# Routed MLP: per-group scatters, rescheduled gathers and residual add, and a paced start of the weight stream

A Trainium2 kernel in raw Bass, reviewed for correctness before it was run.

## The reference

~~~python
import numpy as np
import jax
import jax.numpy as jnp
def _softmax(x, axis=-1):
    return jax.nn.softmax(x, axis=axis)
def _gelu(x):
    return jax.nn.gelu(x, approximate=True)
def _silu(x):
    return jax.nn.silu(x)
def _sigmoid(x):
    return jax.nn.sigmoid(x)
def _layernorm(x, axis=-1, eps=1e-05):
    m = jnp.mean(x, axis=axis, keepdims=True)
    v = jnp.var(x, axis=axis, keepdims=True)
    return (x - m) / jnp.sqrt(v + eps)
def _scatter_add(tgt, idx, src, axis=0):
    return tgt.at[idx].add(src)
def _segment_sum(src, seg, n):
    return jax.ops.segment_sum(src, seg, n)
kernel_name = 'mk_flamingo_gated_d2_seqx_r2_5686af'
def setup_inputs(seed: int=0):
    np.random.seed(seed)
    _w = jnp.asarray
    def _rec_inputs():
        import jax
        import jax.numpy as jnp
        _rk = jax.random.key(seed)
        x = -0.0002928 + 1 * jax.random.normal(jax.random.fold_in(_rk, 1), (4, 1024, 512), jnp.float32)
        _lenS = 1024 - jax.random.randint(jax.random.fold_in(_rk, 7), (4,), 0, max(1, 1024 // 4) + 1, jnp.int32)
        _lenS2 = 64 - jax.random.randint(jax.random.fold_in(_rk, 8), (4,), 0, max(1, 64 // 4) + 1, jnp.int32)
        _ctx_1024P = jax.random.normal(jax.random.fold_in(_rk, 11), (4, 16, 512), jnp.float32)
        _ctx_1024c = jax.random.dirichlet(jax.random.fold_in(_rk, 511), 0.3 * jnp.ones((16,), jnp.float32), (4, 64))
        _ctx_1024t = jnp.einsum('bsk,bkd->bsd', _ctx_1024c, _ctx_1024P)
        _ctx_1024t = _ctx_1024t * jax.lax.rsqrt(jnp.mean(jnp.square(_ctx_1024t)) + 1e-12) * 0.953939
        ctx_1024 = -1.39393e-06 + 0.999914 * (_ctx_1024t + 0.3 * jax.random.normal(jax.random.fold_in(_rk, 611), (4, 64, 512), jnp.float32))
        _g = jax.random.normal(jax.random.fold_in(_rk, 9001), (2, 2), jnp.float32)
        _g = jnp.sign(_g) * jnp.maximum(jnp.abs(_g), 1.0) + (_g == 0) * 1.0
        g_xattn = _g[0]
        g_ffn = _g[1]
        return (x, ctx_1024, g_xattn, g_ffn)
    x, ctx_1024, g_xattn, g_ffn = _rec_inputs()
    def _L0_xattn_setup():
        import jax, jax.numpy as jnp
        import numpy as np
        B, S, D, H = (2, 1024, 512, 16)
        HD = D // H
        SCALE = HD ** (-0.5)
        NEG = -1000000000.0
        key = jax.random.key(seed)
        ks = jax.random.split(key, 7)
        w_std = 1.0 / np.sqrt(D)
        return {'query': jax.random.normal(ks[0], (B, S, D), dtype=jnp.float32), 'key': jax.random.normal(ks[1], (B, S, D), dtype=jnp.float32), 'value': jax.random.normal(ks[2], (B, S, D), dtype=jnp.float32), 'Wq': jax.random.normal(ks[3], (D, D), dtype=jnp.float32) * w_std, 'Wk': jax.random.normal(ks[4], (D, D), dtype=jnp.float32) * w_std, 'Wv': jax.random.normal(ks[5], (D, D), dtype=jnp.float32) * w_std, 'Wo': jax.random.normal(ks[6], (D, D), dtype=jnp.float32) * w_std}
    _L0_xattn_all = _L0_xattn_setup()
    _L0_xattn_in = {k: v for k, v in _L0_xattn_all.items() if k in ('Wq', 'Wk', 'Wv', 'Wo')}
    del _L0_xattn_all
    def _L0_ffn_setup():
        import jax, jax.numpy as jnp
        import numpy as np
        D_MODEL = 512
        HIDDEN = 2048
        N_ROUTING = 2
        key = jax.random.key(seed)
        ks = jax.random.split(key, 10)
        s = 0.02
        x = jax.random.normal(ks[0], (4, 2048, D_MODEL), dtype=jnp.float32)
        gate_w = jax.random.normal(ks[1], (N_ROUTING, D_MODEL), dtype=jnp.float32) * s
        w1 = jax.random.normal(ks[2], (N_ROUTING, D_MODEL, HIDDEN), dtype=jnp.float32) * s
        b1 = jax.random.normal(ks[3], (N_ROUTING, HIDDEN), dtype=jnp.float32) * s
        w2 = jax.random.normal(ks[4], (N_ROUTING, HIDDEN, D_MODEL), dtype=jnp.float32) * s
        b2 = jax.random.normal(ks[5], (N_ROUTING, D_MODEL), dtype=jnp.float32) * s
        sw1 = jax.random.normal(ks[6], (D_MODEL, HIDDEN), dtype=jnp.float32) * s
        sb1 = jax.random.normal(ks[7], (HIDDEN,), dtype=jnp.float32) * s
        sw2 = jax.random.normal(ks[8], (HIDDEN, D_MODEL), dtype=jnp.float32) * s
        sb2 = jax.random.normal(ks[9], (D_MODEL,), dtype=jnp.float32) * s
        return {'x': x, 'gate_w': gate_w, 'w1': w1, 'b1': b1, 'w2': w2, 'b2': b2, 'sw1': sw1, 'sb1': sb1, 'sw2': sw2, 'sb2': sb2}
    _L0_ffn_all = _L0_ffn_setup()
    _L0_ffn_in = {k: v for k, v in _L0_ffn_all.items() if k in ('gate_w', 'w1', 'b1', 'w2', 'b2', 'sw1', 'sb1', 'sw2', 'sb2')}
    del _L0_ffn_all
    def _L1_xattn_setup():
        import jax, jax.numpy as jnp
        import numpy as np
        HIDDEN = 512
        NUM_HEADS = 16
        HEAD_DIM = HIDDEN // NUM_HEADS
        key = jax.random.key(seed)
        ks = jax.random.split(key, 10)
        B, T, S = (2, 1024, 1024)
        sc = 1.0 / np.sqrt(HIDDEN)
        inp = {'tgt': jax.random.normal(ks[0], (B, T, HIDDEN), jnp.float32), 'src': jax.random.normal(ks[1], (B, S, HIDDEN), jnp.float32), 'Wq': jax.random.normal(ks[2], (NUM_HEADS, HIDDEN, HEAD_DIM), jnp.float32) * sc, 'bq': jnp.zeros((NUM_HEADS, HEAD_DIM), jnp.float32), 'Wk': jax.random.normal(ks[3], (NUM_HEADS, HIDDEN, HEAD_DIM), jnp.float32) * sc, 'bk': jnp.zeros((NUM_HEADS, HEAD_DIM), jnp.float32), 'Wv': jax.random.normal(ks[4], (NUM_HEADS, HIDDEN, HEAD_DIM), jnp.float32) * sc, 'bv': jnp.zeros((NUM_HEADS, HEAD_DIM), jnp.float32), 'Wo': jax.random.normal(ks[5], (HIDDEN, HIDDEN), jnp.float32) * sc, 'bo': jnp.zeros((HIDDEN,), jnp.float32)}
        return inp
    _L1_xattn_all = _L1_xattn_setup()
    _L1_xattn_in = {k: v for k, v in _L1_xattn_all.items() if k in ('Wq', 'bq', 'Wk', 'bk', 'Wv', 'bv', 'Wo', 'bo')}
    del _L1_xattn_all
    def _L1_ffn_setup():
        import jax, jax.numpy as jnp
        import numpy as np
        S, B, D, H, DH = (2048, 8, 512, 16, 64)
        def _forward(x, Wg, Wq, bq, Wkv, bkv, Wo, bo, ln_g, ln_b):
            s_len, bsz, d_model = x.shape
            n_head, _, d_head = Wq.shape
            cap = s_len // n_head
            scale = 1.0 / d_head ** 0.5
            h = jnp.transpose(x, (1, 0, 2))
            t = h
            probs = jax.nn.softmax(h @ Wg, axis=-1)
            scores = jnp.transpose(probs, (0, 2, 1))
            _, idx = jax.lax.top_k(scores, cap)
            idx = jnp.sort(idx, axis=-1)
            hg = jnp.take_along_axis(h[:, None, :, :], idx[..., None], axis=2)
            hg = jnp.transpose(hg, (1, 0, 2, 3))
            q = jnp.einsum('hbcd,hde->hbce', hg, Wq) + bq[:, None, None, :]
            kv = jnp.einsum('hbcd,hde->hbce', hg, Wkv) + bkv[:, None, None, :]
            k, v = jnp.split(kv, 2, axis=-1)
            att = jnp.einsum('hbid,hbjd->hbij', q, k) * scale
            p = jax.nn.softmax(att, axis=1)
            av = jnp.einsum('hbij,hbjd->hbid', p, v)
            ao = jnp.einsum('hbid,hde->hbie', av, Wo) + bo
            tok = jnp.transpose(idx, (1, 0, 2))
            b_ids = jnp.arange(bsz)[None, :, None]
            outs = jnp.zeros_like(t).at[b_ids, tok].add(ao)
            y = t + outs
            mu = jnp.mean(y, axis=-1, keepdims=True)
            var = jnp.var(y, axis=-1, keepdims=True)
            yn = (y - mu) * jax.lax.rsqrt(var + 1e-05) * ln_g + ln_b
            return jnp.transpose(yn, (1, 0, 2))
        key = jax.random.key(seed)
        ks = jax.random.split(key, 6)
        s = 0.02
        return {'x': jax.random.normal(ks[0], (S, B, D), jnp.float32), 'attn_mask': jnp.zeros((S, S), jnp.bool_), 'Wg': jax.random.normal(ks[1], (D, H), jnp.float32) * s, 'Wq': jax.random.normal(ks[2], (H, D, DH), jnp.float32) * s, 'bq': jnp.zeros((H, DH), jnp.float32), 'Wkv': jax.random.normal(ks[3], (H, D, 2 * DH), jnp.float32) * s, 'bkv': jnp.zeros((H, 2 * DH), jnp.float32), 'Wo': jax.random.normal(ks[4], (H, DH, D), jnp.float32) * s, 'bo': jnp.zeros((D,), jnp.float32), 'ln_g': jnp.ones((D,), jnp.float32), 'ln_b': jnp.zeros((D,), jnp.float32)}
    _L1_ffn_all = _L1_ffn_setup()
    _L1_ffn_in = {k: v for k, v in _L1_ffn_all.items() if k in ('attn_mask', 'Wg', 'Wq', 'bq', 'Wkv', 'bkv', 'Wo', 'bo', 'ln_g', 'ln_b')}
    del _L1_ffn_all
    return {'x': x, 'ctx_1024': ctx_1024, 'g_xattn': g_xattn, 'g_ffn': g_ffn, 'L0_xattn_Wq': _L0_xattn_in['Wq'], 'L0_xattn_Wk': _L0_xattn_in['Wk'], 'L0_xattn_Wv': _L0_xattn_in['Wv'], 'L0_xattn_Wo': _L0_xattn_in['Wo'], 'L0_ffn_gate_w': _L0_ffn_in['gate_w'], 'L0_ffn_w1': _L0_ffn_in['w1'], 'L0_ffn_b1': _L0_ffn_in['b1'], 'L0_ffn_w2': _L0_ffn_in['w2'], 'L0_ffn_b2': _L0_ffn_in['b2'], 'L0_ffn_sw1': _L0_ffn_in['sw1'], 'L0_ffn_sb1': _L0_ffn_in['sb1'], 'L0_ffn_sw2': _L0_ffn_in['sw2'], 'L0_ffn_sb2': _L0_ffn_in['sb2'], 'L1_xattn_Wq': _L1_xattn_in['Wq'], 'L1_xattn_bq': _L1_xattn_in['bq'], 'L1_xattn_Wk': _L1_xattn_in['Wk'], 'L1_xattn_bk': _L1_xattn_in['bk'], 'L1_xattn_Wv': _L1_xattn_in['Wv'], 'L1_xattn_bv': _L1_xattn_in['bv'], 'L1_xattn_Wo': _L1_xattn_in['Wo'], 'L1_xattn_bo': _L1_xattn_in['bo'], 'L1_ffn_attn_mask': _L1_ffn_in['attn_mask'], 'L1_ffn_Wg': _L1_ffn_in['Wg'], 'L1_ffn_Wq': _L1_ffn_in['Wq'], 'L1_ffn_bq': _L1_ffn_in['bq'], 'L1_ffn_Wkv': _L1_ffn_in['Wkv'], 'L1_ffn_bkv': _L1_ffn_in['bkv'], 'L1_ffn_Wo': _L1_ffn_in['Wo'], 'L1_ffn_bo': _L1_ffn_in['bo'], 'L1_ffn_ln_g': _L1_ffn_in['ln_g'], 'L1_ffn_ln_b': _L1_ffn_in['ln_b']}
def reference(x, ctx_1024, g_xattn, g_ffn, L0_xattn_Wq, L0_xattn_Wk, L0_xattn_Wv, L0_xattn_Wo, L0_ffn_gate_w, L0_ffn_w1, L0_ffn_b1, L0_ffn_w2, L0_ffn_b2, L0_ffn_sw1, L0_ffn_sb1, L0_ffn_sw2, L0_ffn_sb2, L1_xattn_Wq, L1_xattn_bq, L1_xattn_Wk, L1_xattn_bk, L1_xattn_Wv, L1_xattn_bv, L1_xattn_Wo, L1_xattn_bo, L1_ffn_attn_mask, L1_ffn_Wg, L1_ffn_Wq, L1_ffn_bq, L1_ffn_Wkv, L1_ffn_bkv, L1_ffn_Wo, L1_ffn_bo, L1_ffn_ln_g, L1_ffn_ln_b):
    import jax
    import jax.numpy as jnp
    def _L0_xattn_ref(query, key, value, Wq, Wk, Wv, Wo):
        import jax, jax.numpy as jnp
        import numpy as np
        B, S, D, H = (2, 1024, 512, 16)
        HD = D // H
        SCALE = HD ** (-0.5)
        NEG = -1000000000.0
        b, sq, d = query.shape
        sk = key.shape[1]
        q = (query @ Wq.T).reshape(b, sq, H, HD).transpose(0, 2, 1, 3)
        k = (key @ Wk.T).reshape(b, sk, H, HD).transpose(0, 2, 1, 3)
        v = (value @ Wv.T).reshape(b, sk, H, HD).transpose(0, 2, 1, 3)
        scores = jnp.einsum('bhqd,bhkd->bhqk', q, k) * SCALE
        causal = jnp.arange(sq)[:, None] >= jnp.arange(sk)[None, :]
        scores = jnp.where(causal[None, None], scores, NEG)
        attn = jax.nn.softmax(scores, axis=-1)
        out = jnp.einsum('bhqk,bhkd->bhqd', attn, v)
        out = out.transpose(0, 2, 1, 3).reshape(b, sq, d)
        return out @ Wo.T
    def _L0_ffn_ref(x, gate_w, w1, b1, w2, b2, sw1, sb1, sw2, sb2):
        import jax, jax.numpy as jnp
        import numpy as np
        D_MODEL = 512
        HIDDEN = 2048
        N_ROUTING = 2
        B, S, D = x.shape
        xf = x.reshape(-1, D)
        gate_scores = xf @ gate_w.T
        gate_probs = jax.nn.softmax(gate_scores, axis=-1)
        top1 = jnp.argmax(gate_probs, axis=-1)
        one_hot = jax.nn.one_hot(top1, N_ROUTING, dtype=xf.dtype)
        masked = xf[None, :, :] * one_hot.T[:, :, None]
        h = jax.nn.relu(jnp.einsum('end,edh->enh', masked, w1) + b1[:, None, :])
        expert_out = jnp.einsum('enh,ehd->end', h, w2) + b2[:, None, :]
        routing_output = expert_out.sum(axis=0)
        shared = jax.nn.relu(xf @ sw1 + sb1) @ sw2 + sb2
        return (routing_output + shared).reshape(B, S, D)
    def _L1_xattn_ref(tgt, src, Wq, bq, Wk, bk, Wv, bv, Wo, bo):
        import jax, jax.numpy as jnp
        import numpy as np
        HIDDEN = 512
        NUM_HEADS = 16
        HEAD_DIM = HIDDEN // NUM_HEADS
        q = jnp.einsum('btd,hdk->bhtk', tgt, Wq) + bq[None, :, None, :]
        k = jnp.einsum('bsd,hdk->bhsk', src, Wk) + bk[None, :, None, :]
        v = jnp.einsum('bsd,hdk->bhsk', src, Wv) + bv[None, :, None, :]
        scale = 1.0 / jnp.sqrt(jnp.asarray(HEAD_DIM, q.dtype))
        scores = jnp.einsum('bhtk,bhsk->bhts', q, k) * scale
        weights = jax.nn.softmax(scores, axis=-1)
        out = jnp.einsum('bhts,bhsk->bhtk', weights, v)
        B, H, T, Dh = out.shape
        h = out.transpose(0, 2, 1, 3).reshape(B, T, H * Dh)
        return h @ Wo + bo
    def _L1_ffn_ref(x, attn_mask, Wg, Wq, bq, Wkv, bkv, Wo, bo, ln_g, ln_b):
        import jax, jax.numpy as jnp
        import numpy as np
        S, B, D, H, DH = (2048, 8, 512, 16, 64)
        def _forward(x, Wg, Wq, bq, Wkv, bkv, Wo, bo, ln_g, ln_b):
            s_len, bsz, d_model = x.shape
            n_head, _, d_head = Wq.shape
            cap = s_len // n_head
            scale = 1.0 / d_head ** 0.5
            h = jnp.transpose(x, (1, 0, 2))
            t = h
            probs = jax.nn.softmax(h @ Wg, axis=-1)
            scores = jnp.transpose(probs, (0, 2, 1))
            _, idx = jax.lax.top_k(scores, cap)
            idx = jnp.sort(idx, axis=-1)
            hg = jnp.take_along_axis(h[:, None, :, :], idx[..., None], axis=2)
            hg = jnp.transpose(hg, (1, 0, 2, 3))
            q = jnp.einsum('hbcd,hde->hbce', hg, Wq) + bq[:, None, None, :]
            kv = jnp.einsum('hbcd,hde->hbce', hg, Wkv) + bkv[:, None, None, :]
            k, v = jnp.split(kv, 2, axis=-1)
            att = jnp.einsum('hbid,hbjd->hbij', q, k) * scale
            p = jax.nn.softmax(att, axis=1)
            av = jnp.einsum('hbij,hbjd->hbid', p, v)
            ao = jnp.einsum('hbid,hde->hbie', av, Wo) + bo
            tok = jnp.transpose(idx, (1, 0, 2))
            b_ids = jnp.arange(bsz)[None, :, None]
            outs = jnp.zeros_like(t).at[b_ids, tok].add(ao)
            y = t + outs
            mu = jnp.mean(y, axis=-1, keepdims=True)
            var = jnp.var(y, axis=-1, keepdims=True)
            yn = (y - mu) * jax.lax.rsqrt(var + 1e-05) * ln_g + ln_b
            return jnp.transpose(yn, (1, 0, 2))
        return _forward(x, Wg, Wq, bq, Wkv, bkv, Wo, bo, ln_g, ln_b)
    x = x + jnp.tanh(g_xattn[0]) * _L0_xattn_ref(_layernorm(x, axis=-1), ctx_1024, ctx_1024, L0_xattn_Wq, L0_xattn_Wk, L0_xattn_Wv, L0_xattn_Wo)
    x = x + jnp.tanh(g_ffn[0]) * _L0_ffn_ref(_layernorm(x, axis=-1), L0_ffn_gate_w, L0_ffn_w1, L0_ffn_b1, L0_ffn_w2, L0_ffn_b2, L0_ffn_sw1, L0_ffn_sb1, L0_ffn_sw2, L0_ffn_sb2)
    x = x + jnp.tanh(g_xattn[1]) * _L1_xattn_ref(_layernorm(x, axis=-1), ctx_1024, L1_xattn_Wq, L1_xattn_bq, L1_xattn_Wk, L1_xattn_bk, L1_xattn_Wv, L1_xattn_bv, L1_xattn_Wo, L1_xattn_bo)
    x = x + jnp.tanh(g_ffn[1]) * _L1_ffn_ref(_layernorm(x, axis=-1), L1_ffn_attn_mask, L1_ffn_Wg, L1_ffn_Wq, L1_ffn_bq, L1_ffn_Wkv, L1_ffn_bkv, L1_ffn_Wo, L1_ffn_bo, L1_ffn_ln_g, L1_ffn_ln_b)
    return x
_drawn_inputs = setup_inputs
def setup_inputs(seed=0):
    import zlib
    import numpy as np
    out = dict(_drawn_inputs(seed))
    spreads = {'g_ffn': (-1.0, 0.2),
     'L1_xattn_bq': (0.0, 0.516),
     'L1_xattn_bk': (0.0, 0.8),
     'L1_xattn_bv': (0.0, 0.1),
     'L1_xattn_bo': (0.0, 0.1),
     'L1_ffn_bq': (0.0, 0.1),
     'L1_ffn_bkv': (0.0, 0.1),
     'L1_ffn_bo': (0.0, 0.1),
     'L1_ffn_ln_g': (1.0, 0.2),
     'L1_ffn_ln_b': (0.0, 0.1)}
    factors = {'L0_ffn_b1': 5.523, 'L0_ffn_b2': 3.111, 'L0_ffn_sb1': 7.534, 'L0_ffn_sb2': 4.58}
    for name, (base, spread) in spreads.items():
        noise = np.random.default_rng([zlib.crc32(name.encode()), seed]).standard_normal(out[name].shape)
        drawn = base * np.exp(spread * noise) if base else spread * noise
        out[name] = jnp.asarray(drawn.astype(out[name].dtype))
    for name, factor in factors.items():
        out[name] = (out[name] * factor).astype(out[name].dtype)
    return out
~~~

## The kernel before

This version passed the check below.

Parts that the change does not touch are left out, as marked.

~~~python
from contextlib import ExitStack
import concourse.bass as bass
from concourse import mybir
F32 = mybir.dt.float32
F32R = mybir.dt.float32r
I32 = mybir.dt.int32
ALU = mybir.AluOpType
ACT = mybir.ActivationFunctionType
AX = mybir.AxisListType
P = 128
BATCH, SEQ, D = 4, 1024, 512
KEYS = 64
HEADS, HD = 16, 32
HIDDEN = 2048
TOK = BATCH * SEQ
TILE = 512
SUB = TILE // P
KC = D // P
NT = TOK // TILE
TPB = SEQ // TILE
CH = HIDDEN // P
WCOL = 2 * D + 1
HALF = TILE // 2
LIST = TOK + HALF
GROUPS = TOK // P
SCALE = HD ** -0.5
NEG = -1e9
EPS = 1e-5
def allocators(nc, ctx, prefix):
# ... lines 30 to 34 left out
    def sb(name, shape, dt=F32):
        return ctx.enter_context(nc.sbuf_tensor(prefix + name, shape, dt))
    def ps(name, cols=512):
        return ctx.enter_context(nc.psum_tensor(prefix + name, [P, cols], F32))
    def sem(name):
        sems.append(nc.alloc_semaphore(prefix + name))
# ... lines 41 to 51 left out
def context(nc, ctx_t, wk, wv, bk, bv, k_out, v_out, order, spare_rows):
    with ExitStack() as ctx:
# ... lines 54 to 70 left out
        WEIGHTS = [(l, n) for l in range(2) for n in range(2)]
        USES = KC + 2
        block = ctx.enter_context(nc.Block())
        @block.sync
        def _(sp):
# ... lines 76 to 87 left out
            for l in range(2):
                sp.wait_ge(k_built, KC * (l + 1))
                sp.dma_start(k_out[l].rearrange("p h g n -> p (h g n)"),
                             k_all[:, l].bitcast(F32).rearrange("p h g n -> p (h g n)")).then_inc(stored, 16)
                for b in range(2):
                    sp.wait_ge(v_built, 2 * l + b + 1)
                    sp.dma_start(v_out[l, b].rearrange("p h n -> p (h n)"),
                                 v_all[:, l, b].bitcast(F32).rearrange("p h n -> p (h n)")).then_inc(stored, 16)
            sp.wait_ge(stored, 96)
            sp.wait_ge(filled, 16 + 16 * len(spare_rows))
        @block.gpsimd
# ... lines 99 to 172 left out
def attention(nc, layer, x_in, x_out, wq, wo, bq, gates, k_dram, v_dram, row_dram):
# ... lines 174 to 176 left out
    with ExitStack() as ctx:
# ... lines 178 to 224 left out
        QT, TURN, PV, XT, OUT = "qt", "turn", "pv", "xt", "out"
        FULL_STEP = [(QT, 0), (QT, 1), (TURN, 0), (TURN, 1), (QT, 2), (TURN, 2), (TURN, 3), (PV, 0),
                     (QT, 3), (TURN, 4), (TURN, 5), (PV, 1), (TURN, 6), (TURN, 7), (PV, 2),
                     (XT, 0), (XT, 1), (PV, 3), (XT, 2), (XT, 3), (OUT, 0), (OUT, 1), (OUT, 2), (OUT, 3)]
        NO_XT_STEP = [use for use in FULL_STEP if use[0] != XT]
        LAST_STEP = [use for use in NO_XT_STEP if use[0] != QT]
        OPENING = [(XT, i) for i in range(4)] + [(QT, i) for i in range(4)] + [(XT, i) for i in range(4)]
        N_OPEN, N_STEP = len(OPENING), len(FULL_STEP)
        N_OUT = SUB
        SCORES = {(PV, 2): 0, (PV, 3): 1, (OUT, 0): 2, (OUT, 2): 3}
        EXPONENT = {(PV, 3): 0, (OUT, 0): 1, (OUT, 2): 2}
        SUM = {(PV, 3): 0, (OUT, 0): 1, (OUT, 2): 2}
        STATS = {(QT, 0): 0, (QT, 1): 1, (TURN, 1): 2, (QT, 2): 3}
        NORM = {(TURN, 6): 0, (TURN, 7): 1, (PV, 2): 2, (XT, 0): 3}
        LAST_NORM = {(TURN, 2): 0, (TURN, 3): 1, (PV, 0): 2, (TURN, 4): 3}
        PEELED = 2
        LOOP_END = NT - 2
# ... lines 242 to 263 left out
        ALL_USES = N_OPEN + N_STEP * LOOP_END + len(NO_XT_STEP) + len(LAST_STEP)
# ... lines 265 to 280 left out
        def _(sp):
            sp.dma_start(x[:, 0], xv[0]).then_inc(x_loaded[0], 16)
            sp.dma_start(res[:, 0], wq.rearrange("(k p) n -> p k n", p=P)).then_inc(w_in[0], 16)
            sp.dma_start(x[:, 1], xv[1]).then_inc(x_loaded[1], 16)
            sp.dma_start(gate_in[:, :], gates.to_broadcast([P, 4])).then_inc(small_in, 16)
            sp.dma_start(bias_q[:, :], bq).then_inc(small_in, 16)
            if final:
                for r in range(3):
                    sp.dma_start(rows[:, r, :], row_dram[r:r + 1, :].to_broadcast([P, D])).then_inc(small_in, 16)
            sp.dma_start(res[:, 1], wo.rearrange("(k p) n -> p k n", p=P)).then_inc(w_in[1], 16)
            sp.wait_ge(cleared, 2)
            load_k(sp, 0)
            load_v(sp, 0)
            for t in range(2):
                sp.wait_ge(w_ready, t + 1)
                sp.dma_start(res[:, t], xv[t]).then_inc(res_loaded[t], 16)
            def step(s):
                if s.has_w:
                    sp.wait_ge(full, s.use - 8)
                    sp.dma_start(x[:, s.par], xv[s.u + 2]).then_inc(x_loaded[s.par], 16)
                if not (isinstance(s.u, int) and s.u < 2):
                    sp.wait_ge(stored, 16 * (s.u - 1))
                    sp.dma_start(res[:, s.par], xv[s.u]).then_inc(res_loaded[s.par], 16)
                if s.has_last:
                    if final:
                        sp.wait_ge(out_ready, SUB * s.u)
                    else:
                        sp.wait_ge(free, s.use)
                    sp.dma_start(ov[s.u - 1], res[:, 1 - s.par]).then_inc(stored, 16)
                if s.has_v and s.par == 1:
                    sp.wait_ge(full, s.after((PV, 3)))
# ... lines 312 to 316 left out
            for i in range(SUB):
                if final:
                    sp.wait_ge(out_ready, SUB * (NT - 1) + i + 1)
                else:
                    sp.wait_ge(free, ALL_USES - SUB + i + 1)
                sp.dma_start(ov[NT - 1, :, i], res[:, (NT - 1) % 2, i]).then_inc(stored, 16)
            sp.wait_ge(stored, 16 * (NT - 1 + SUB))
        @block.gpsimd
        def _(pool):
# ... lines 326 to 376 left out
            def step(s):
# ... lines 378 to 381 left out
                if final:
# ... lines 383 to 386 left out
                    if s.has_last:
                        last_norm_affine(s.u - 1)
                        pool.wait_ge(f_scaled, 2 * s.u)
                        pool.tensor_tensor(res[:, 1 - s.par], res[:, 1 - s.par], normed[:],
                                           ALU.add).then_inc(out_ready, SUB)
                for i in range(SUB):
                    if s.has_v:
# ... lines 394 to 398 left out
        def _(act):
            def weights_hi(m, w):
                act.wait_ge(w_in[m], 16)
                act.activation(w[:, 0], res[:, m], ACT.Copy).then_inc(w_hi, 1)
            def norm(t, par, groups=range(SUB)):
                for i in groups:
                    if i == 0:
# ... lines 406 to 411 left out
            def last_norm(t, par, i):
                if i == 0:
                    act.wait_ge(f_ready, t + 1)
                    if not (isinstance(t, int) and t == 0):
                        act.wait_ge(out_ready, SUB * t)
                act.activation(normed[:, i], res[:, par, i], ACT.Identity,
                               bias=f_shift[:, i:i + 1], scale=f_scale[:, i:i + 1]).then_inc(f_normed, 1)
# ... lines 419 to 456 left out
        def _(dve):
            def weights_lo(m, w):
                dve.wait_ge(w_hi, m + 1)
                dve.tensor_tensor(w[:, 1], res[:, m], w[:, 0].bitcast(F32), ALU.subtract).then_inc(w_ready, 1)
            def norm_stats(t, par, loads):
                for i in range(SUB):
                    group_stats(t, par, loads, i)
                norm_mean(t)
            def group_stats(t, par, loads, i):
                if i == 0:
                    dve.wait_ge(x_loaded[par], 16 * loads)
                    if not (isinstance(t, int) and t == 0):
                        dve.wait_ge(normed_x, SUB * t)
# ... lines 470 to 511 left out
            def residual(s, i, k):
# ... lines 513 to 517 left out
                dve.scalar_tensor_tensor(out=res[:, s.par, i], in0=bank[k % 4][:, :], scalar=gate[:, layer:layer + 1],
                                         in1=res[:, s.par, i], op0=ALU.mult, op1=ALU.add).then_inc(free, 1)
            def last_stats(s, i):
                if i == 0 and s.has_last:
                    dve.wait_ge(f_ready, s.u)
                dve.wait_ge(free, s.after((OUT, i)))
                dve.bn_stats(f_stats[:, i, :], res[:, s.par, i, :]).then_inc(f_chain, 1)
            def last_mean(s):
                dve.wait_ge(f_chain, (SUB + 1) * s.u + SUB)
# ... lines 527 to 530 left out
            def last_output(i):
                at, before = normed[:, i], 2 * (NT - 1) + 2 * i
                dve.wait_ge(f_normed, SUB * (NT - 1) + i + 1)
                dve.tensor_tensor(at, at, rows[:, 1, :], ALU.mult).then_inc(f_scaled, 1)
                dve.wait_ge(f_scaled, before + 1)
                dve.tensor_tensor(at, at, rows[:, 2, :], ALU.add).then_inc(f_scaled, 1)
                dve.wait_ge(f_scaled, before + 2)
                dve.tensor_tensor(res[:, (NT - 1) % 2, i], res[:, (NT - 1) % 2, i], at, ALU.add).then_inc(out_ready, 1)
            def opening():
                norm_stats(0, 0, 1)
# ... lines 541 to 590 left out
        def _(pe):
            pe.wait_ge(made, 2)
            def turn_x(par, k, at):
                for i in range(SUB):
                    mm = pe.transpose(bank[at % 4][:, i * P:(i + 1) * P], x[:, par, i, k * P:(k + 1) * P], ident[:, :])
                return mm
            def query(m, at):
                for k in range(KC):
                    mm = product3(pe, bank[at % 4][:, :], [wq_hl[:, h, k, m * P:(m + 1) * P] for h in range(2)],
# ... lines 600 to 626 left out
            def step(s):
                for k, (kind, a) in enumerate(s.plan):
                    if (kind, a) == (QT, 0):
                        pe.wait_ge(free, N_OPEN if isinstance(s.u, int) and s.u == 0 else s.use - 4)
                    if s.has_v and (kind, a) in SCORES:
                        if SCORES[kind, a] == 0:
# ... lines 633 to 653 left out
                    elif kind == OUT:
                        if isinstance(s.u, int) and (s.u, a) == (0, 0):
                            pe.wait_ge(w_ready, 2)
                        if a == 0:
                            pe.wait_ge(free, s.after((PV, 3)))
                        for g in range(KC):
                            mm = product3(pe, bank[k % 4][:, :],
                                          [heads_t[:, h, g, a * P:(a + 1) * P] for h in range(2)],
                                          [wo_hl[:, h, g] for h in range(2)], g == 0, g == KC - 1)
                    else:
                        mm = query(a, k)
                    mm.then_inc(full, 1)
            steps(pe, opening, step)
def mlp(nc, routed, x_in, res_in, x_out, w_all, gates, gate_w, bias_rows, order, experts, starts, fallback):
    tiles = NT + 1 if routed else NT
    xv = x_in[0:TOK, :].rearrange("(t s p) d -> t p s d", s=SUB, p=P)
    rv = res_in[0:TOK, :].rearrange("(t s p) d -> t p s d", s=SUB, p=P)
    ov = x_out[0:TOK, :].rearrange("(t s p) d -> t p s d", s=SUB, p=P)
    with ExitStack() as ctx:
        sb, ps, sem = allocators(nc, ctx, "mr_" if routed else "ms_")
        RING = 4 if routed else 2
        stage = sb("stage", [P, RING, WCOL])
        w_hl = sb("w", [P, 2, CH, 2 * D], F32R)
        b1 = sb("b1", [P, CH])
        x = sb("x", [P, SUB, D])
        xt = sb("xt", [P, 2, KC, TILE], F32R)
        hidden = sb("hidden", [P, 2, TILE])
        h_hl = sb("h", [P, 2, 2, TILE], F32R)
        res = sb("res", [P, SUB, D])
        ident = sb("ident", [P, P])
        minus_half, eps, zero = (sb(n, [P, SUB]) for n in ("minus_half", "eps", "zero"))
        gate_in = sb("gate_in", [P, 4])
        gate = sb("gate", [P, 4])
        stats = sb("stats", [P, SUB, 6])
        waited = sb("waited", [P, 1])
        mean_var = sb("mean_var", [P, SUB, 2])
        rstd = sb("rstd", [P, SUB])
        shift = sb("shift", [P, SUB])
        if routed:
            x_list = sb("x_list", [P, SUB], I32)
            res_list = sb("res_list", [P, SUB], I32)
            fall = sb("fall", [P, D])
            carrier = sb("carrier", [P, 5])
        else:
            gate_rows = sb("gate_rows", [P, 2, D])
            product = sb("product", [P, D])
            score = sb("score", [P, SUB, 2])
            is_second = sb("is_second", [P, GROUPS])
            other = sb("other", [P, 4, D + 1])
            relu_b1 = sb("relu_b1", [P, 4])
            fall_sum = sb("fall_sum", [P, 2, D])
            bias3 = sb("bias3", [3, D])
            upto = sb("upto", [P, P])
            ones = sb("ones", [P, P])
            totals, before, rank, token_f, spot, zeros = (
                sb(n, [P, GROUPS]) for n in ("totals", "before", "rank", "token_f", "spot", "zeros"))
            token, place = sb("token", [P, GROUPS], I32), sb("place", [P, GROUPS], I32)
            first_half = sb("first_half", [1, NT], I32)
            expert_i, start_i = (sb(n, [1, NT + 1], I32) for n in ("expert_i", "start_i"))
            first_f, middle, expert_f, start_f, seconds = (
                sb(n, [1, k]) for n, k in (("first_f", NT), ("middle", NT), ("expert_f", NT + 1), ("start_f", NT + 1), ("seconds", 1)))
            order_made, counted, chain, scattered, facts_out, first_scored, fall_w_in, fall_relu, fall_terms, fall_full, fall_row = (
                sem(n) for n in ("order_made", "counted", "chain", "scattered", "facts_out", "first_scored", "fall_w_in", "fall_relu",
                                 "fall_terms", "fall_full", "fall_row"))
            PLACED, PLANNED = 10, 20
        hid_bank = [ps(f"hid{i}") for i in range(2)]
        turn_bank = [ps(f"turn{i}") for i in range(2)]
        out_bank = [ps(f"out{i}") for i in range(SUB)]
        (small_in, made, gate_done, x_loaded, res_loaded, stored, norm_chain, rstd_done, norm_ready,
         normed_x, turn_full, turn_hi, turn_free, w_split, w_ready, hid_full, hid_hi, hid_ready, piece_done,
         out_ready, fall_in, fall_added, x_list_in, res_list_in, scored, chosen) = (
            sem(n) for n in (
                "small_in", "made", "gate_done", "x_loaded", "res_loaded", "stored", "norm_chain",
                "rstd_done", "norm_ready", "normed_x", "turn_full", "turn_hi", "turn_free", "w_split",
                "w_ready", "hid_full", "hid_hi", "hid_ready", "piece_done", "out_ready",
                "fall_in", "fall_added", "x_list_in", "res_list_in", "scored", "chosen"))
        w_in = [sem(f"w_in{r}") for r in range(RING)]
        AHEAD = 3
        LOADS = 64 if routed else 16
        block = ctx.enter_context(nc.Block())
        def tiles_loop(eng, body):
            end = NT - 1
            body(0, True)
            with eng.Fori(1, end) as s:
                body(s, True)
            for s in range(end, tiles):
                body(s, s + 1 < tiles)
        def loads_until(t):
            return LOADS * t + LOADS * groups(t) // SUB
        def groups(t):
            return HALF // P if isinstance(t, int) and t == NT else SUB
        def tile_start(sp, t):
            return sp.value_load(starts[0:1, bass.ds(t, 1)], min_val=0, max_val=(LIST - groups(t) * P) // HALF)
        def list_rows(start, t):
            return order[bass.ds(start * HALF, groups(t) * P), :].rearrange("(p g) o -> p (g o)", p=P)
        @block.sync
        def _(sp):
            sp.dma_start(gate_in[:, :], gates.to_broadcast([P, 4])).then_inc(small_in, 16)
            if not routed:
                for e in range(2):
                    sp.dma_start(gate_rows[:, e, :], gate_w[e:e + 1, :].to_broadcast([P, D])).then_inc(small_in, 16)
                sp.dma_start(x[:], xv[0]).then_inc(x_loaded, 16)
            else:
                start = tile_start(sp, 0)
                sp.dma_start(x_list[:, :], list_rows(start, 0)).then_inc(x_list_in, 16)
            def weights(s, which, lists=None):
                for j in range(CH):
                    if not (isinstance(s, int) and CH * s + j < RING):
                        sp.wait_ge(w_ready, CH * s + j - RING + 1)
                    sp.dma_start(stage[:, j % RING, :], which[j]).then_inc(w_in[j % RING], 16)
                    if lists and j == 2 * RING:
                        lists()
            if routed:
                def body(s, more):
                    e = sp.value_load(experts[0:1, bass.ds(s, 1)], min_val=0, max_val=1)
                    rows = list_rows(tile_start(sp, s), s)
                    if more:
                        next_rows = list_rows(tile_start(sp, s + 1), s + 1)
                    def lists():
                        if not (isinstance(s, int) and s == 0):
                            sp.wait_ge(stored, 64 * s)
                        sp.dma_start(res_list[:, 0:groups(s)], rows).then_inc(res_list_in, 16)
                        sp.dma_start(fall[:, :], fallback[e]).then_inc(fall_in, 16)
                        if more:
                            sp.wait_ge(x_loaded, 64 * (s + 1))
                            sp.dma_start(x_list[:, 0:groups(s + 1)], next_rows).then_inc(x_list_in, 16)
                    weights(s, w_all[e + 1], lists)
                tiles_loop(sp, body)
            else:
                sp.dma_start(bias3[:, :], bias_rows).then_inc(small_in, 16)
                def loads(s, more):
                    if not (isinstance(s, int) and s == 0):
                        sp.wait_ge(stored, 16 * s)
                    sp.dma_start(res[:], rv[s]).then_inc(res_loaded, 16)
                    if not (isinstance(s, int) and s == 0):
                        sp.wait_ge(fall_terms, 4 * s)
                    for n in range(4):
                        sp.dma_start(other[:, n, :], w_pieces[n % 2][s, n // 2]).then_inc(fall_w_in, 16)
                    if more:
                        sp.wait_ge(turn_full, KC * (s + 1))
                        sp.wait_ge(scored, SUB * (s + 1))
                        sp.dma_start(x[:], xv[s + 1]).then_inc(x_loaded, 16)
                w_pieces = [w_all[1 + e].rearrange("(s n) p c -> s n p c", n=2)[:, :, :, D:WCOL] for e in range(2)]
                def body(s, more):
                    if isinstance(s, int) and s == 0:
                        weights(0, w_all[0], lambda: loads(0, True))
                    else:
                        loads(s, more)
                    if not more:
                        sp.wait_ge(chain, PLANNED)
                        sp.dma_start(experts, expert_i[:, :]).then_inc(facts_out, 16)
                        sp.dma_start(starts, start_i[:, :]).then_inc(facts_out, 16)
                        for e in range(2):
                            sp.wait_ge(fall_row, e + 1)
                            sp.dma_start(fallback[e], fall_sum[:, e, :]).then_inc(facts_out, 16)
                    sp.wait_ge(out_ready, SUB * (s + 1))
                    sp.dma_start(ov[s], res[:]).then_inc(stored, 16)
                tiles_loop(sp, body)
                sp.wait_ge(stored, 16 * tiles)
                sp.wait_ge(scattered, 16 * GROUPS)
                sp.wait_ge(facts_out, 64)
        @block.gpsimd
        def _(pool):
            diagonal(pool, ident, made)
            for m, value in ((minus_half, -0.5), (eps, EPS), (zero, 0.0)):
                pool.memset(m[:, :], value).then_inc(made, 1)
            pool.wait_ge(made, 5)
            def gather(dst, lists, lists_in, table, loaded, s):
                pool.wait_ge(lists_in, 16 * (s + 1))
                at = 0 if dst is x else 1
                pool.tensor_tensor(carrier[:, at:at + 1], zero[:, 0:1], zero[:, 0:1], ALU.add)
                for g in range(groups(s)):
                    pool.indirect_dma_start(
                        out=dst[:, g, :], out_offset=None, in_=table,
                        in_offset=bass.IndirectOffsetOnAxis(ap=lists[:, g:g + 1], axis=0)).then_inc(loaded, 16)
            def scatter(s, at=2):
                pool.wait_ge(out_ready, SUB * s + groups(s))
                pool.tensor_tensor(carrier[:, at:at + 1], zero[:, 0:1], zero[:, 0:1], ALU.add)
                for g in range(groups(s)):
                    pool.indirect_dma_start(
                        out=x_out, out_offset=bass.IndirectOffsetOnAxis(ap=res_list[:, g:g + 1], axis=0),
                        in_=res[:, g, :], in_offset=None).then_inc(stored, 16)
            def norm_rstd(t):
                pool.wait_ge(norm_chain, 2 * t + 2)
                pool.tensor_tensor(rstd[:, :], mean_var[:, :, 1], eps[:, :], ALU.add).then_inc(rstd_done, 1)
                pool.wait_ge(rstd_done, 2 * t + 1)
                pool.tensor_tensor(rstd[:, :], rstd[:, :], minus_half[:, :], ALU.pow).then_inc(rstd_done, 1)
            def split(s, j):
                pool.wait_ge(w_split, CH * s + j + 1)
                pool.tensor_tensor(b1[:, j:j + 1], stage[:, j % RING, 2 * D:WCOL], zero[:, 0:1], ALU.add)
                pool.tensor_tensor(w_hl[:, 1, j], stage[:, j % RING, 0:2 * D], w_hl[:, 0, j].bitcast(F32),
                                   ALU.subtract).then_inc(w_ready, 1)
            if routed:
                gather(x, x_list, x_list_in, x_in, x_loaded, 0)
            else:
                pool.memset(fall_sum[:], 0.0).then_inc(order_made, 1)
                pool.memset(upto[:, :], 1.0).then_inc(order_made, 1)
                pool.memset(ones[:, :], 1.0).then_inc(order_made, 1)
                pool.memset(zeros[:, :], 0.0).then_inc(order_made, 1)
                pool.iota(token[:, :], pattern=[[P, GROUPS]], base=0, channel_multiplier=1).then_inc(order_made, 1)
                pool.iota(first_half[:, :], pattern=[[TILE // HALF, NT]], base=0, channel_multiplier=0).then_inc(order_made, 1)
                pool.wait_ge(order_made, 2)
                pool.affine_select(out=upto[:, :], in_=upto[:, :], compare_op=ALU.is_ge, fill=0.0,
                                   base=0, pattern=[[1, P]], channel_multiplier=-1).then_inc(order_made, 1)
            norm_rstd(0)
            for j in range(AHEAD):
                split(0, j)
            def body(s, more):
                first = isinstance(s, int) and s == 0
                for j in range(CH):
                    if j + AHEAD < CH:
                        if routed or first:
                            split(s, j + AHEAD)
                    elif routed and more:
                        split(s + 1, j + AHEAD - CH)
                    if routed and j == 0 and not first:
                        scatter(s - 1, 2 if more else 4)
                    if routed and j == 1:
                        if not first:
                            pool.wait_ge(stored, 64 * s)
                        gather(res, res_list, res_list_in, res_in, res_loaded, s)
                    if routed and j == 3 and more:
                        pool.wait_ge(turn_full, KC * (s + 1))
                        gather(x, x_list, x_list_in, x_in, x_loaded, s + 1)
                    if more and j == 9:
                        norm_rstd(s + 1)
                if not routed and not more:
                    pool.wait_ge(chain, PLACED)
                    for g in range(GROUPS):
                        pool.indirect_dma_start(
                            out=order, out_offset=bass.IndirectOffsetOnAxis(ap=place[:, g:g + 1], axis=0),
                            in_=token[:, g:g + 1], in_offset=None).then_inc(scattered, 16)
            tiles_loop(pool, body)
            if routed:
                scatter(tiles - 1, 3)
                pool.wait_ge(stored, 16 * (LIST // P))
        @block.scalar
        def _(act):
            act.wait_ge(small_in, 16 if routed else 64)
            act.activation(gate[:, :], gate_in[:, :], ACT.Tanh).then_inc(gate_done, 1)
            def norm(t):
                act.wait_ge(norm_ready, t + 1)
                for i in range(groups(t)):
                    act.activation(x[:, i], x[:, i], ACT.Identity, bias=shift[:, i:i + 1],
                                   scale=rstd[:, i:i + 1]).then_inc(normed_x, 1)
            def turn_halves(t):
                for k in range(KC):
                    act.wait_ge(turn_full, KC * t + k + 1)
                    act.activation(xt[:, 0, k, 0:groups(t) * P], turn_bank[k % 2][:, 0:groups(t) * P], ACT.Copy).then_inc(turn_hi, 1)
            def split(s, j):
                act.wait_ge(w_in[j % RING], 16 * (CH // RING * s + j // RING + 1))
                if not (isinstance(s, int) and s == 0):
                    act.wait_ge(piece_done, CH * s + j - CH + 1)
                act.activation(w_hl[:, 0, j], stage[:, j % RING, 0:2 * D], ACT.Copy).then_inc(w_split, 1)
            def split_ahead(s, j, more):
                if j + AHEAD < CH:
                    if routed or (isinstance(s, int) and s == 0):
                        split(s, j + AHEAD)
                elif routed and more:
                    split(s + 1, j + AHEAD - CH)
            split(0, 0)
# ... lines 915 to 918 left out
            def body(s, more):
                n = groups(s) * P
                for j in range(CH):
                    split_ahead(s, j, more)
                    if j == 11 and more:
                        norm(s + 1)
                    act.wait_ge(hid_full, CH * s + j + 1)
                    if not (isinstance(s, int) and CH * s + j < 2):
                        act.wait_ge(piece_done, CH * s + j - 1)
                    for dst in (hidden[:, j % 2, 0:n], h_hl[:, j % 2, 0, 0:n]):
# ... lines 929 to 934 left out
        def _(dve):
            dve.wait_ge(gate_done, 1)
            def norm_stats(t):
                dve.wait_ge(x_loaded, loads_until(t))
                if not (isinstance(t, int) and t == 0):
                    dve.wait_ge(normed_x, SUB * t)
                for i in range(groups(t)):
                    last = dve.bn_stats(stats[:, i, :], x[:, i, :])
                last.then_inc(norm_chain, 1)
                dve.wait_ge(norm_chain, 2 * t + 1)
                dve.tensor_copy(waited[:, :], stats[:, 0, 0:1])
                for i in range(groups(t)):
                    last = dve.bn_aggr(mean_var[:, i, :], stats[:, i, :])
                last.then_inc(norm_chain, 1)
# ... lines 949 to 968 left out
            def fall_term(s, n):
                if n == 0:
                    dve.wait_ge(fall_w_in, 64 * (s + 1))
                    if not (isinstance(s, int) and s == 0):
                        dve.wait_ge(fall_terms, 4 * s)
                    dve.tensor_scalar(relu_b1[:, :], other[:, :, D], 0.0, None, ALU.max).then_inc(fall_relu, 1)
                    dve.wait_ge(fall_relu, s + 1)
                if not (isinstance(s, int) and s == 0 and n < 2):
                    dve.wait_ge(fall_terms, 4 * s + n - 1)
                at = fall_sum[:, n % 2, :]
                dve.scalar_tensor_tensor(out=at, in0=other[:, n, 0:D], scalar=relu_b1[:, n:n + 1], in1=at,
                                         op0=ALU.mult, op1=ALU.add).then_inc(fall_terms, 1)
            def fall_rows():
                for e in range(2):
                    dve.wait_ge(fall_full, e + 1)
                    dve.tensor_scalar(fall_sum[:, e, :], turn_bank[e][:, :], gate[:, 2:3], None,
                                      ALU.mult).then_inc(fall_row, 1)
            def places():
# ... lines 987 to 1008 left out
                link(dve.tensor_scalar(start_f[:, NT:NT + 1], seconds[:, :], -2.0, 2.0 * NT, ALU.mult, ALU.add))
                link(dve.tensor_scalar(middle[:, 0:1], start_f[:, NT:NT + 1], float(HALF), None, ALU.mult))
                link(dve.tensor_scalar(expert_f[:, NT:NT + 1], middle[:, 0:1], of_second, float(TOK),
                                       ALU.add, ALU.is_ge))
                link(dve.tensor_copy(start_i[:, :], start_f[:, :]))
                link(dve.tensor_copy(expert_i[:, :], expert_f[:, :]))
            norm_stats(0)
            norm_shift(0)
            turn_los(0)
            if not routed:
                gate_scores(0)
                dve.wait_ge(order_made, 7)
            def body(s, more):
                n = groups(s) * P
                for j in range(CH):
                    if more and j == 8:
                        norm_stats(s + 1)
                    if more and j == 10:
                        norm_shift(s + 1)
                    if more and j == 13 and not routed:
                        gate_scores(s + 1)
                    dve.wait_ge(hid_hi, CH * s + j + 1)
                    dve.tensor_tensor(h_hl[:, j % 2, 1, 0:n], hidden[:, j % 2, 0:n], h_hl[:, j % 2, 0, 0:n].bitcast(F32),
                                      ALU.subtract).then_inc(hid_ready, 1)
                    if not routed and j in (4, 5, 6, 7):
                        fall_term(s, j - 4)
                    if not routed and not more and j == 2:
                        places()
                    if not routed and not more and j == 10:
                        fall_rows()
                    if routed and j == 6:
                        dve.wait_ge(fall_in, 16 * (s + 1))
                        dve.wait_ge(res_loaded, loads_until(s))
                        rows = res[:, 0:groups(s)]
                        dve.tensor_tensor(rows, rows, fall[:, :].unsqueeze(1).to_broadcast([P, groups(s), D]),
                                          ALU.add).then_inc(fall_added, 1)
                if more:
                    turn_los(s + 1)
                if routed:
                    dve.wait_ge(fall_added, s + 1)
                else:
                    dve.wait_ge(res_loaded, LOADS * (s + 1))
                dve.wait_ge(piece_done, CH * (s + 1))
                for i in range(groups(s)):
                    dve.scalar_tensor_tensor(out=res[:, i], in0=out_bank[i][:, :], scalar=gate[:, 2:3],
                                             in1=res[:, i], op0=ALU.mult, op1=ALU.add).then_inc(out_ready, 1)
            tiles_loop(dve, body)
        @block.tensor
        def _(pe):
            pe.wait_ge(made, 2)
            if not routed:
                pe.wait_ge(order_made, 7)
            def turn(t, ks=range(KC)):
                if ks[0] == 0:
                    pe.wait_ge(normed_x, SUB * t + groups(t))
                for k in ks:
                    if not (isinstance(t, int) and KC * t + k < 2):
                        pe.wait_ge(turn_free, KC * t + k - 1)
                    for i in range(groups(t)):
                        mm = pe.transpose(turn_bank[k % 2][:, i * P:(i + 1) * P], x[:, i, k * P:(k + 1) * P],
                                          ident[:, :])
                    mm.then_inc(turn_full, 1)
            def up(s, j):
                pe.wait_ge(w_ready, CH * s + j + 1 if routed else j + 1)
                if not (isinstance(s, int) and CH * s + j < 2):
                    pe.wait_ge(hid_ready, CH * s + j - 1)
                if j == 0:
                    pe.wait_ge(turn_free, KC * (s + 1))
                for k in range(KC):
                    n = groups(s) * P
                    mm = product3(pe, hid_bank[j % 2][:, 0:n], [w_hl[:, h, j, k * P:(k + 1) * P] for h in range(2)],
                                  [xt[:, h, k, 0:n] for h in range(2)], k == 0, k == KC - 1)
                mm.then_inc(hid_full, 1)
            def down(s, j):
                pe.wait_ge(hid_ready, CH * s + j + 1)
                if j == 0 and not (isinstance(s, int) and s == 0):
                    pe.wait_ge(out_ready, SUB * s)
                for i in range(groups(s)):
                    mm = product3(pe, out_bank[i][:, :], [h_hl[:, j % 2, h, i * P:(i + 1) * P] for h in range(2)],
                                  [w_hl[:, h, j, D:2 * D] for h in range(2)], j == 0, j == CH - 1)
# ... lines 1089 to 1114 left out
def program(nc, x, ctx_t, gates, wq, wk, wv, wo, bq, bk, bv, rows1, gate_w, w_all, mlp_rows, out):
    def dram(name, shape, dt=F32):
        return nc.dram_tensor(name, shape, dt, kind="Internal").ap()
# ... lines 1118 to 1131 left out
def kernel(**inputs):
# ... lines 1133 to 1165 left out
    args = {k: nc.dram_tensor(k, v.shape, mybir.dt.from_np(v.dtype), kind="ExternalInput").ap()
            for k, v in arrays.items()}
    out = nc.dram_tensor("out", (TOK, D), F32, kind="ExternalOutput").ap()
# ... lines 1169 to 1172 left out
~~~

## The change

The change smooths the routed MLP's GpSimd queue. Each 128-row group of a finished tile is scattered as soon as its own residual is ready, one group per weight piece, instead of four in a burst behind the last group. The next tile's x gather now runs before the residual gather, and the fallback add moves back from piece 6 to piece 10 to suit. On the first tile the sync queue also holds back the weight stream until most of the x gather has landed, so the opening gathers do not share the DMA engines with weights.

~~~diff
--- before.py
+++ after.py
@@ -692,9 +692,9 @@
         if routed:
             x_list = sb("x_list", [P, SUB], I32)
             res_list = sb("res_list", [P, SUB], I32)
             fall = sb("fall", [P, D])
-            carrier = sb("carrier", [P, 5])
+            carrier = sb("carrier", [P, 2 + 3 * SUB])
         else:
             gate_rows = sb("gate_rows", [P, 2, D])
             product = sb("product", [P, D])
             score = sb("score", [P, SUB, 2])
@@ -776,8 +776,10 @@
                         sp.dma_start(fall[:, :], fallback[e]).then_inc(fall_in, 16)
                         if more:
                             sp.wait_ge(x_loaded, 64 * (s + 1))
                             sp.dma_start(x_list[:, 0:groups(s + 1)], next_rows).then_inc(x_list_in, 16)
+                    if isinstance(s, int) and s == 0:
+                        sp.wait_ge(x_loaded, 48)
                     weights(s, w_all[e + 1], lists)
                 tiles_loop(sp, body)
             else:
                 sp.dma_start(bias3[:, :], bias_rows).then_inc(small_in, 16)
@@ -825,15 +827,14 @@
                 for g in range(groups(s)):
                     pool.indirect_dma_start(
                         out=dst[:, g, :], out_offset=None, in_=table,
                         in_offset=bass.IndirectOffsetOnAxis(ap=lists[:, g:g + 1], axis=0)).then_inc(loaded, 16)
-            def scatter(s, at=2):
-                pool.wait_ge(out_ready, SUB * s + groups(s))
+            def scatter(s, g, at):
+                pool.wait_ge(out_ready, SUB * s + g + 1)
                 pool.tensor_tensor(carrier[:, at:at + 1], zero[:, 0:1], zero[:, 0:1], ALU.add)
-                for g in range(groups(s)):
-                    pool.indirect_dma_start(
-                        out=x_out, out_offset=bass.IndirectOffsetOnAxis(ap=res_list[:, g:g + 1], axis=0),
-                        in_=res[:, g, :], in_offset=None).then_inc(stored, 16)
+                pool.indirect_dma_start(
+                    out=x_out, out_offset=bass.IndirectOffsetOnAxis(ap=res_list[:, g:g + 1], axis=0),
+                    in_=res[:, g, :], in_offset=None).then_inc(stored, 16)
             def norm_rstd(t):
                 pool.wait_ge(norm_chain, 2 * t + 2)
                 pool.tensor_tensor(rstd[:, :], mean_var[:, :, 1], eps[:, :], ALU.add).then_inc(rstd_done, 1)
                 pool.wait_ge(rstd_done, 2 * t + 1)
@@ -865,17 +866,17 @@
                         if routed or first:
                             split(s, j + AHEAD)
                     elif routed and more:
                         split(s + 1, j + AHEAD - CH)
-                    if routed and j == 0 and not first:
-                        scatter(s - 1, 2 if more else 4)
-                    if routed and j == 1:
+                    if routed and j < SUB and not first:
+                        scatter(s - 1, j, (2 if more else 2 + SUB) + j)
+                    if routed and j == 5 and more:
+                        pool.wait_ge(turn_full, KC * (s + 1))
+                        gather(x, x_list, x_list_in, x_in, x_loaded, s + 1)
+                    if routed and j == 6:
                         if not first:
                             pool.wait_ge(stored, 64 * s)
                         gather(res, res_list, res_list_in, res_in, res_loaded, s)
-                    if routed and j == 3 and more:
-                        pool.wait_ge(turn_full, KC * (s + 1))
-                        gather(x, x_list, x_list_in, x_in, x_loaded, s + 1)
                     if more and j == 9:
                         norm_rstd(s + 1)
                 if not routed and not more:
                     pool.wait_ge(chain, PLACED)
@@ -884,9 +885,10 @@
                             out=order, out_offset=bass.IndirectOffsetOnAxis(ap=place[:, g:g + 1], axis=0),
                             in_=token[:, g:g + 1], in_offset=None).then_inc(scattered, 16)
             tiles_loop(pool, body)
             if routed:
-                scatter(tiles - 1, 3)
+                for g in range(groups(tiles - 1)):
+                    scatter(tiles - 1, g, 2 + 2 * SUB + g)
                 pool.wait_ge(stored, 16 * (LIST // P))
         @block.scalar
         def _(act):
             act.wait_ge(small_in, 16 if routed else 64)
@@ -1035,9 +1037,9 @@
                     if not routed and not more and j == 2:
                         places()
                     if not routed and not more and j == 10:
                         fall_rows()
-                    if routed and j == 6:
+                    if routed and j == 10:
                         dve.wait_ge(fall_in, 16 * (s + 1))
                         dve.wait_ge(res_loaded, loads_until(s))
                         rows = res[:, 0:groups(s)]
                         dve.tensor_tensor(rows, rows, fall[:, :].unsqueeze(1).to_broadcast([P, groups(s), D]),
~~~

## The check

The check is the build for the chip, then a run in the instruction-level simulator with its race detector on. The run must end, and the outputs must be finite and agree with the reference within bounds. The ways it can end:

A. it passes
B. a data race: two accesses to the same memory (SBUF, PSUM or DRAM) that nothing orders, a PSUM bank conflict among them
C. a semaphore race: a wait that different increments can meet, or an increment or clear that is not ordered with a wait and can change what the wait sees
D. deadlock or hang: instructions wait on each other for ever, whether the build finds the cycle, the simulator stops, or the run times out
E. NaN or inf turns up in an output or on the way
F. wrong values: finite, but they differ from the reference by more than the check allows
G. a read of memory that was never written or still holds another tile's data, or an access out of bounds
H. the build refuses the kernel: no space, an operand or instruction that the hardware rules do not allow, or a check of the builder such as low-precision accumulation
I. the chip stops the program with an error

## The review, before the run

Constants for the routed pass: `SUB=4`, `KC=4`, `CH=16`, `RING=4`, `AHEAD=3`, nine tiles. `groups(8)=2`; every other tile has four groups.

**Scatter counts.** `scatter(s, g, at)` waits for `SUB * s + g + 1`. DVE raises `out_ready` by 1 per group, in order on one engine, so group g is final. Bodies 1 to 8 scatter tiles 0 to 7, all with four groups. The tail scatters two. `stored` totals 64·8+32 = 544 = `16 * (LIST // P)`. Safe.

**Carrier columns.** Columns 0 and 1 serve the gathers, 2–5 the loop, 6–9 body 8, and 10–11 the tail. The width is 14. A loop column is rewritten one body later, after `norm_rstd` at Pool j=9 has waited on Pool's own `rstd_done` increment, which comes behind the carrier writes. Safe.

**`res` and `res_list`.** Group DMAs of tile s-1 read both. SP reloads `res_list` only after `stored >= 64*s`. Pool regathers `res` after the same count. The DVE add waits for `loads_until(s)`, which is 544 on tile 8. Safe.

**`x` and `x_list`.** The x gather at j=5 still waits for `turn_full >= KC*(s+1)`. It now precedes Pool's own `stored` wait. Its `x_list_in` wait depends on an SP load issued after SP's `stored >= 64*s`, so earlier scatters remain ordered before it even if DRAM tensors were shared.

**Deadlock.**
- SP reaches `lists()` after issuing piece 8, which needs split 4 (Pool j=1). It then needs the scatters at Pool j=0..3, whose deepest split is piece 6, already issued.
- Pool j=5 needs piece 8, issued before `lists()`. Pool j=6 needs piece 9, issued after it.
- DVE j=8 needs the j=5 gather, and DVE j=10 needs the j=6 gather and `norm_rstd` at Pool j=9. None of the splits that Pool needs up to there depends on those DVE points: split 12 needs ACT past j=8, hence DVE past j=6 only.
- The new SP wait in body 0 depends on the tile 0 gather. That gather needs only `x_list`, which SP issued earlier. No cycle.

**Fallback add at j=10.** It still precedes `dve.wait_ge(fall_added, s + 1)`. `fall` is reloaded only after the tile is stored. The arithmetic and operands are unchanged.

**Least trusted: `sp.wait_ge(x_loaded, 48)`.** Tile 0's gather issues four indirect DMAs back to back, each `.then_inc(loaded, 16)` on the single semaphore `x_loaded`, with no wait between them. The total is 64.

Any three of the four completions reach 48, so the increments that release SP are not fixed. On hardware the individual engine completions of all four can add to 48 as well. The Trainium skill's DMA page (DMA: Bandwidth & Descriptors) says DMAs sharing a queue are not ordered in completion, and warns against several in-flight DMAs on one semaphore with an intermediate wait.

No data hangs on this wait: SP only starts filling `stage`, and `lists()` later waits for the full 64. Values would therefore be right. A detector that checks semaphores themselves can still reject it.

The rest of the visible code avoids this form. `w_in` has one semaphore per ring slot, attention uses `x_loaded[par]` and `res_loaded[t]`, and the other waits on `x_loaded`, `res_loaded`, `stored` and `fall_w_in` ask for everything issued so far. Only an assumption of in-order completion on the GpSimd queue would make 48 legal. A wait of 64 would close the question.

Chances: A 0.29, B 0.05, C 0.58, D 0.03, E 0.01, F 0.01, G 0.01, H 0.01, I 0.01.

Forecast: C

## The result

The version failed with a semaphore race.

~~~text
SemaphoreRace: SP (I-13567) waits for semaphore $103 mr_x_loaded >= 48, which can be met by Pool (I-6713) (incremented it to 16), Pool (I-6716) (incremented it to 32), Pool (I-6719) (incremented it to 48) and also by Pool (I-6716) (incremented it to 32), Pool (I-6719) (incremented it to 48), Pool (I-6722) (incremented it to 64): on hardware the wait may pass after either.
~~~

## The repair

A later version passed the same check. Against the failing version:

~~~diff
--- before.py
+++ after.py
@@ -755,36 +755,36 @@
                 sp.dma_start(x[:], xv[0]).then_inc(x_loaded, 16)
             else:
                 start = tile_start(sp, 0)
                 sp.dma_start(x_list[:, :], list_rows(start, 0)).then_inc(x_list_in, 16)
             def weights(s, which, lists=None):
                 for j in range(CH):
                     if not (isinstance(s, int) and CH * s + j < RING):
                         sp.wait_ge(w_ready, CH * s + j - RING + 1)
                     sp.dma_start(stage[:, j % RING, :], which[j]).then_inc(w_in[j % RING], 16)
+                    if routed and isinstance(s, int) and (s, j) == (0, 0):
+                        sp.wait_ge(x_loaded, 64)
                     if lists and j == 2 * RING:
                         lists()
             if routed:
                 def body(s, more):
                     e = sp.value_load(experts[0:1, bass.ds(s, 1)], min_val=0, max_val=1)
                     rows = list_rows(tile_start(sp, s), s)
                     if more:
                         next_rows = list_rows(tile_start(sp, s + 1), s + 1)
                     def lists():
                         if not (isinstance(s, int) and s == 0):
                             sp.wait_ge(stored, 64 * s)
                         sp.dma_start(res_list[:, 0:groups(s)], rows).then_inc(res_list_in, 16)
                         sp.dma_start(fall[:, :], fallback[e]).then_inc(fall_in, 16)
                         if more:
                             sp.wait_ge(x_loaded, 64 * (s + 1))
                             sp.dma_start(x_list[:, 0:groups(s + 1)], next_rows).then_inc(x_list_in, 16)
-                    if isinstance(s, int) and s == 0:
-                        sp.wait_ge(x_loaded, 48)
                     weights(s, w_all[e + 1], lists)
                 tiles_loop(sp, body)
             else:
                 sp.dma_start(bias3[:, :], bias_rows).then_inc(small_in, 16)
                 def loads(s, more):
                     if not (isinstance(s, int) and s == 0):
                         sp.wait_ge(stored, 16 * s)
                     sp.dma_start(res[:], rv[s]).then_inc(res_loaded, 16)
                     if not (isinstance(s, int) and s == 0):
~~~

## Which parts matter

Each of these was run through the same check:

- only the part of the repair at lines 764 to 764 (from `if lists and j == 2 * RING:`) of the failing version: failed with a semaphore race, as before
- only the part of the repair at lines 780 to 781 (from `if isinstance(s, int) and s == 0:`) of the failing version: passed the check

## Why

In the failing version the sync queue opens the first routed tile with this wait:

`if isinstance(s, int) and s == 0:`
`sp.wait_ge(x_loaded, 48)`

The increments come from the GpSimd queue. `gather(x, x_list, x_list_in, x_in, x_loaded, 0)` loops over `groups(0)`, which is `SUB = 4`. It issues four indirect DMAs, each with `.then_inc(loaded, 16)`, all on the one semaphore `x_loaded`. No wait stands between them, so all four can be in flight together and the total they reach is 64.

Forty-eight is three increments of 16 out of four. Nothing orders the completions, so any three of the four can supply it. The tool prints two such sets. One is I-6713, I-6716 and I-6719. The other is I-6716, I-6719 and I-6722, which is the case where the first DMA is the last to finish. The values 16, 32, 48 and 64 in the message are those the increments gave in the simulated run. The objection is that the wait could also pass after another set.

No second gather can add to `x_loaded` at that point. The next x gather waits on `x_list_in`, whose next load SP issues later, inside `lists()`. The ambiguity is therefore wholly among the four DMAs of tile 0.

`lists()` waits on the same semaphore for `64 * (s + 1)`. At that moment exactly that much has been issued, so only one set of increments can meet it, and the tool does not name it.

**The repair.** It has two parts, and the runs of the parts separate them.

- Deleting the two lines with the wait for 48, and nothing else, passed. This part removes the fault.
- Adding only `sp.wait_ge(x_loaded, 64)` after piece 0 left the wait for 48 ahead of it and failed with a semaphore race as before. This part does not remove the fault.

The deletion is a cure: the wait that different increments could meet no longer exists, and no data depended on it. SP goes on to fill `stage`, which the gather does not touch, and `lists()` still waits for the full 64 before reloading `x_list`.

The added wait keeps a form of the pacing. It lets one weight piece out, then holds the rest until the whole gather has landed. Since it asks for all four DMAs, it can be met in only one way, and the full repair passed with it.

The rest of the change has nothing to do with the failure: the per-group scatters, the wider `carrier`, the reordered gathers and the fallback add at `j == 10`. The deletion-only run contains all of it and passed.

The evidence does not settle two things. Changing 48 to 64 in place, ahead of piece 0, is not run. Nothing shown measures whether any form of the pacing helps speed.

## On a chip

On a chip the wait could pass at a varying moment, but by the code this would shift only when SP's later loads begin, the weight pieces into `stage` first, so no wrong values would be expected (not run on a chip). The Trainium skill's page "DMA: Bandwidth & Descriptors" supports the tool's objection: a GpSimd-issued DMA counts up engine by engine, so with several in flight on one semaphore an intermediate value does not say which bytes have landed. The same wait guarding a read of `x` could let stale data through.

## The review in hindsight

The forecast was right, and it named the exact line and mechanism. The deciding step was to count the increments behind the new wait: four DMAs of 16 with no wait between them, a total of 64, and a threshold of 48. From that followed "Any three of the four completions reach 48"; the tool prints two of those sets.

It also kept two questions apart. It showed that no data hangs on the wait, and did not take that as proof that the semaphore itself was sound. Comparing the line with the other DMA waits it listed, which use one semaphore per slot or ask for everything issued so far, showed 48 to be the odd one out.

The review's suggestion, "A wait of 64 would close the question.", holds only if 64 replaces 48. A wait of 64 added after piece 0 while 48 stayed still failed. The in-place replacement is not run. Its clearance of the scatter and gather schedule is borne out by the run that only deleted the wait.

## What to carry to other kernels

When a change adds a wait on a semaphore that several in-flight DMAs share, add up all the increments that can have been issued before the wait passes, those of DMAs issued later included, and compare the sum with the threshold. Where nothing orders the completions, a threshold below that sum can be met by different subsets, and the checker rejected this one even though no data depended on the wait. Wait for the full amount that can be in flight, or give each transfer in flight its own semaphore. Adding a correct wait later does not excuse the partial one.
